# A change to a kernel

A Trainium2 kernel in raw Bass. Each change is traced through the code before it is run; then its result is given, and at the end why.

## The inputs

The reference program's inputs, by name, type and shape:

~~~text
L0_attn_hidden_states: float32 [1, 1024, 512]
L0_attn_wq: float32 [512, 512]
L0_attn_bq: float32 [512]
L0_attn_wk: float32 [512, 512]
L0_attn_bk: float32 [512]
L0_attn_wv: float32 [512, 512]
L0_attn_bv: float32 [512]
L0_attn_wl: float32 [512, 512]
L0_attn_bl: float32 [512]
L0_ffn_k0: bool [512, 512]
L0_ffn_s0: float32 []
L0_ffn_k1: bool [512, 512]
L0_ffn_s1: float32 []
L0_ffn_k2: bool [512, 512]
L0_ffn_s2: float32 []
L1_attn_Wq: float32 [512, 512]
L1_attn_Wk: float32 [512, 512]
L1_attn_Wv: float32 [512, 512]
L1_attn_Wo: float32 [512, 512]
L1_ffn_gate_w: float32 [16, 512]
L1_ffn_w_gate_up: float32 [16, 256, 512]
L1_ffn_w_down: float32 [16, 512, 128]
L1_ffn_shared_w_gate_up: float32 [1024, 512]
L1_ffn_shared_w_down: float32 [512, 512]
~~~

## The kernel

This version passes the check below. Parts that the changes do not touch are left out, as marked.

~~~python
from contextlib import ExitStack
import concourse.bass as bass
from concourse import mybir
F32 = mybir.dt.float32
F32R = mybir.dt.float32r
BF16 = mybir.dt.bfloat16
U8 = mybir.dt.uint8
U32 = mybir.dt.uint32
I32 = mybir.dt.int32
ALU = mybir.AluOpType
ACT = mybir.ActivationFunctionType
AX = mybir.AxisListType.X
P = 128
D = 512
DC = D // P
T = 1024 // P
G = 4
# ... lines 18 to 20 left out
E = 16
SE = 4
TOP = 2
NB = T * TOP + E - 1
WB, XB_, YB_ = 4, 4, 3
YG = 11
EPS = 1e-5
SCALE = HD ** -0.5
CONSTS = 5 * 16
# ... lines 30 to 40 stand in the diff
        self.number, self.taken = {}, 0
    def fill(self, pe, name):
        n, size = len(self.number), len(self.banks)
# ... lines 44 to 47 left out
        return self.banks[n % size]
    def filled(self, engine, name):
        n = self.number[name]
        engine.wait_ge(self.full, n + 1)
        return self.banks[n % len(self.banks)]
# ... lines 53 to 59 left out
def build(nc, x, wq, wk, wv, bias, k0, k1, k2, s0, s1, s2, aq, ak, av, ao, gate, experts, shared,
          rope_c, factor_c, table_c, out, xs, ys):
    with ExitStack() as ctx:
        def sb(name, shape, dt):
            return ctx.enter_context(nc.sbuf_tensor(name, shape, dt))
        def sem(name):
            return ctx.enter_context(nc.semaphore(name))
        banks = [ctx.enter_context(nc.psum_tensor(f"bank{i}", [P, 512], F32)) for i in range(8)]
        X = sb("X", [P, T, D], F32)
        W = sb("W", [P, 8, DC * D], F32R)
        XR = sb("XR", [P, 2 * DC * G * P], F32R)
        XT = XR[:, :].rearrange("p (a c n) -> p a c n", a=2, c=DC)
        RP = sb("RP", [P, 8192], F32R)
        FP = sb("FP", [P, 18432], F32)
# ... lines 74 to 88 left out
        before = sb("before", [P, P], BF16)
# ... lines 90 to 113 left out
        raw_c = [FP[:, a:a + DC * D] for a in (4096, 10752, 12800, 14848)]
# ... lines 115 to 122 left out
        co = FP[:, 13824:14336]
        XT2 = XR[:, 0:2048].rearrange("p (b a c n) -> p b a c n", b=2, a=2, c=DC)
# ... lines 125 to 137 left out
        rank, first, full, block_no = (table[:, a:b] for a, b in ((0, E), (E, E + E * E), (E + E * E, E + E * E + T),
                                                                 (E + E * E + T, TABLE)))
        lg, l2, tmp = (FP[:, 8704 + 128 * n:8832 + 128 * n].rearrange("p (t e) -> p t e", e=E) for n in range(3))
        oh, oslot = (FP[:, a:a + 256].rearrange("p (k t e) -> p k t e", k=TOP, e=E) for a in (9088, 9344))
        ranks = FP[:, 9600:9600 + (T + 1) * E].rearrange("p (t e) -> p t e", e=E)
        nblocks, base, ends = (FP[:, 9744 + E * n:9744 + E * (n + 1)] for n in range(3))
        over = FP[:, 9792:9920].rearrange("p (e k) -> p e k", k=T)
# ... lines 145 to 156 stand in the diff
        C = Ring(banks[4:6], sem("cbank_full"), sem("cbank_free"))
        S = Ring(banks[6:8], sem("sbank_full"), sem("sbank_free"))
        x_in = [sem(f"x_in{g}") for g in range(2)]
# ... lines 160 to 176 left out
        XBank = Ring(banks[0:1], sem("xtbank_full"), sem("xtbank_free"))
        YBank = Ring(banks[1:2], sem("ybank_full"), sem("ybank_free"))
        consts_in = sem("consts_in")
        bias_in = sem("bias_in")
        gate_in = sem("gate_in")
# ... lines 182 to 187 stand in the diff
        pool = sem("pool_step")
        small_ready = sem("small_ready")
# ... lines 190 to 193 left out
        x_ready = sem("x_ready")
# ... lines 195 to 212 left out
        logits_shifted = sem("logits_shifted")
        logits_exp = sem("logits_exp")
# ... lines 215 to 220 stand in the diff
            cur, prev = i % 3, (i - 1) % 3
            if i == 0:
                return cur, 0
            if prev < cur:
                return slice(prev, cur + 1, cur - prev), P
            return slice(cur, prev + 1, prev - cur), 0
        def halves(e):
            return [(W[:, 2 * e + a, 0:DC * 2 * P].rearrange("p (c g n) -> p c g n", c=DC, g=2),
                     W[:, 2 * e + a, DC * 2 * P:WCOLS]) for a in range(2)]
        def last_fill(k):
            return ("up", k, 1 if ITEMS[k][0] == "shared" else 0)
        item_of = {item[1]: k for k, item in enumerate(ITEMS) if item[0] == "block"}
        block = ctx.enter_context(nc.Block())
        @block.sync
        def _(sp):
            xin = x.rearrange("(g t p) n -> g p t n", g=2, p=P)
            sp.dma_start(biasf, bias.rearrange("(a b) n -> a b n", a=1)).then_inc(bias_in, 16)
            sp.dma_start(X[:, 0:G, :], xin[0]).then_inc(x_in[0], 16)
            for n, w in ((0, wq), (2, wv), (1, wk)):
                sp.dma_start(raw_a[n].rearrange("p (c n) -> p c n", c=DC), w.rearrange("(c p) n -> p c n", p=P)).then_inc(wa_in[n], 16)
            sp.dma_start(rope[:, :, :, :], rope_c.rearrange("(t p) a d -> p t a d", p=P)).then_inc(consts_in, 16)
            sp.dma_start(factor[:, :, :], factor_c).then_inc(consts_in, 16)
            for n, s in enumerate((s0, s1, s2)):
                sp.dma_start(scales[:, n:n + 1], s.broadcast_to([P, 1])).then_inc(consts_in, 16)
            sp.dma_start(X[:, G:T, :], xin[1]).then_inc(x_in[1], 16)
            for n, k in enumerate((k0, k1, k2)):
                if n >= 1:
                    sp.wait_ge(k_ready, 1 + (n - 1) * DC)
                sp.dma_start(kraw[:, :, :], k.rearrange("(c p) n -> p c n", p=P)).then_inc(k_in[n], 16)
            sp.wait_ge(zeros_ready, 1)
            for b in range(0, NB, 4):
                n = min(4, NB - b)
# ... lines 253 to 261 stand in the diff
                sp.dma_start(wblock[e % 2], shared[e]).then_inc(shared_in[e % 2], 16)
                if e == 1:
                    sp.dma_start(gates.rearrange("p (c e) -> p c e", c=DC), gate.rearrange("(c p) e -> p c e", p=P)).then_inc(gate_in, 16)
                    sp.dma_start(table, table_c).then_inc(gate_in, 16)
            def load_weights(b):
                if b < 2:
                    sp.wait_ge(we_split, b + 3)
                if b >= WB:
                    sp.wait_ge(down_done, item_of[b - WB] + 1)
                e = nc.sync.value_load(owner[0:1, b:b + 1], min_val=0, max_val=E - 1)
                sp.dma_start(wblock[b % WB], experts[bass.ds(e, 1), :, :].rearrange("a p n -> (a p) n")).then_inc(wblock_in[b % WB], 16)
            def load_tokens(b):
                if b >= XB_:
                    sp.wait_ge(XBank.full, b - XB_ + 1)
                sp.dma_start(xblock[:, b % XB_, :], xs[b * P:(b + 1) * P, :]).then_inc(xblock_in[b % XB_], 16)
            sp.wait_ge(owner_ready, 1)
            for b in range(WB - 1):
                load_weights(b)
            sp.wait_ge(scattered, 16 * TOP * T)
# ... lines 281 to 288 left out
            for t in range(T):
                sp.wait_ge(x_ready, 3 * T + t + 1)
                sp.dma_start(out[t * P:(t + 1) * P, :], X[:, t, :]).then_inc(out_done, 16)
            sp.wait_ge(out_done, 16 * T)
        @block.tensor
        def _(pe):
            def product(bank, terms):
                for n, (lhs, rhs) in enumerate(terms):
                    mm = nc.tensor.matmul(bank, lhs, rhs, start=(n == 0), stop=(n == len(terms) - 1))
                return mm
            def split_terms(lhs, rhs):
                return [t for lh, ll, rh, rl in zip(*lhs, *rhs) for t in ((lh, rh), (lh, rl), (ll, rh))]
            def transpose_row(name, src):
                b = V.fill(pe, name)
                for c in range(DC):
                    mm = nc.tensor.transpose(b[:, c * P:(c + 1) * P], src[:, c * P:(c + 1) * P], ident[:, :])
                mm.then_inc(V.full, 1)
            def tokens(j):
                return [[XT[:, a, c, j * P:(j + 1) * P] for c in range(DC)] for a in range(2)]
            def tokens2(b):
                return [[XT2[:, b, a, c, :] for c in range(DC)] for a in range(2)]
            def chunks(w):
                return [[m[:, c, :] for c in range(DC)] for m in w]
            pe.wait_ge(ident_ready, 2)
            for g in range(2):
# ... lines 314 to 318 left out
                def project(n):
                    pe.wait_ge(w_split, 1 + (0, 2, 1).index(n))
                    for j in range(G):
# ... lines 322 to 324 left out
                        product(b[:, :], terms + split_terms(tokens(j), chunks(wsplit(n)))).then_inc(A.full, 1)
                def to_heads(ring, n, src, count):
                    A.drained(pe, ("rows", g, n, G - 1))
                    for a in range(count // 4):
# ... lines 329 to 331 left out
                        mm.then_inc(ring.full, 1)
# ... lines 333 to 338 left out
                def scores(c):
                    b = C.fill(pe, ("scores", g, c))
                    for s in range(CH):
                        for j in range(G):
                            q = slice(32 * j, 32 * j + HD)
                            mm = nc.tensor.matmul(b[32 * j:32 * j + 32, s * H:(s + 1) * H], qT[q, c * CH + s, :],
                                                  kT[q, c * CH + s, :], start=True, stop=True)
                    mm.then_inc(C.full, 1)
                def values(c):
                    pe.wait_ge(pt_ready, g * NCH + c + 1)
                    b = S.fill(pe, ("values", g, c))
                    for s in range(CH):
                        for j in range(G):
                            q = slice(32 * j, 32 * j + 32)
                            mm = nc.tensor.matmul(b[q, s * HD:(s + 1) * HD], pT[q, c % 2, s, :],
                                                  vT[q, c * CH + s, :], start=True, stop=True)
                    mm.then_inc(S.full, 1)
                A.drained(pe, ("heads", g, 0, H // 4 - 1))
                V.drained(pe, ("heads", g, 1, H // 4 - 1))
                scores(0)
                scores(1)
# ... lines 360 to 374 stand in the diff
                    for m in range(4):
                        mm = nc.tensor.transpose(b[:, m * P:(m + 1) * P], cx[:, :, 4 * a + m], ident[:, :])
                    mm.then_inc(V.full, 1)
            def turn_x1(t):
                pe.wait_ge(x_ready, t + 1)
                transpose_row(("x1", t), X[:, t, :])
            def hidden(g, layer):
# ... lines 382 to 387 left out
                for o in range(DC):
                    b = A.fill(pe, ("hidden", g, layer, o))
                    product(b[:, :], [(K[layer][:, c, o * P:(o + 1) * P], src[:, a, c, :]) for c in range(DC) for a in range(2)])\
                        .then_inc(A.full, 1)
            def last_layer(g):
                pe.wait_ge(h_ready, (2 * g + 2) * DC)
                pe.wait_ge(k_ready, 1 + 2 * DC)
                for j in range(G):
                    b = V.fill(pe, ("ffn", g * G + j))
                    product(b[:, :], [(h2[g][:, a, c, j * P:(j + 1) * P], K[2][:, c, :]) for c in range(DC) for a in range(2)])\
                        .then_inc(V.full, 1)
# ... lines 399 to 402 left out
            turn_x1(G + 2)
            turn_x1(G + 3)
# ... lines 405 to 410 stand in the diff
                    b = A.fill(pe, name + (a,))
                    for m in range(4):
                        pr = 2 * (4 * a + m)
                        mm = nc.tensor.transpose(b[:, m * P:(m + 1) * P], src[:, pr:pr + 2, :], ident[:, :])
                    mm.then_inc(A.full, 1)
            def half(hh):
                return slice(KS * hh, KS * hh + KS)
            def turn_x(i):
                pe.wait_ge(x_ready, T + i + 1)
# ... lines 420 to 428 stand in the diff
            def stack_queries(i):
                pe.wait_ge(qsp_ready, i + 1)
                stack(("qstack", i), qsp[:, i % 2])
            def context_rows(i):
                for a in range(2):
                    pe.wait_ge(ctx_ready, 2 * i + a + 1)
                    b = V.fill(pe, ("context2", i, a))
                    for m in range(4):
                        mm = nc.tensor.transpose(b[:, m * P:(m + 1) * P], cT[:, (4 * a + m) * P:(4 * a + m + 1) * P], ident[:, :])
                    mm.then_inc(V.full, 1)
            def turn_context(i):
                V.drained(pe, ("context2", i, 1))
# ... lines 441 to 447 stand in the diff
                slots, m0 = window(i)
                n = P if i == 0 else 2 * P
# ... lines 450 to 456 left out
                mm.then_inc(V.full, 1)
            def key_scores(i, hg):
                r = half(hg % 2)
                for w in range(1 if i == 0 else 2):
# ... lines 461 to 465 left out
                    mm.then_inc(S.full, 1)
            def weigh(i, hg):
# ... lines 468 to 471 left out
                for m in range(4):
                    h = 8 * (hg // 2) + 2 * m + hg % 2
                    for w in range(nw):
                        mm = nc.tensor.matmul(C.banks[h // 16][32 * (h % 4):32 * (h % 4) + 32, (h // 4 % 4) * P:(h // 4 % 4 + 1) * P],
                                              vaug[:, (i - w) % 3, h, :], PT[:, hg % 2, w, m, :],
                                              start=(w == 0), stop=(w == nw - 1))
                mm.then_inc(weighed, 1)
            pe.wait_ge(pads_ready, 5)
# ... lines 480 to 486 stand in the diff
                    stack(("qmstack", i), qsp[:, i % 2])
                if last:
                    context_rows(i - 1)
                if following:
                    project2(i + 1, 1, V)
                    project2(i + 1, 2, A)
                if last:
                    turn_context(i - 1)
                if following:
                    project2(i + 1, 0, V)
                    stack_keys(i + 1)
                if last:
                    output(i - 1)
                if following:
                    stack_queries(i + 1)
            between(-1)
# ... lines 503 to 505 left out
            for i in range(T):
                between(i)
                A.drained(pe, ("qmstack", i, 3) if i == T - 1 else ("qstack", i + 1, 3))
                for hg in range(8):
                    key_scores(i, hg)
                    if i + 1 < T:
                        row_scores(i + 1, 2 * hg)
                        row_scores(i + 1, 2 * hg + 1)
# ... lines 514 to 527 stand in the diff
                product(b[0:E, :], split_terms([[gr[:, a, c, :] for c in range(DC)] for a in range(2)], x3)).then_inc(V.full, 1)
            V.drained(pe, ("logitsT", 1))
            b = V.fill(pe, "logits")
            for t in range(T):
                mm = nc.tensor.transpose(b[:, t * E:(t + 1) * E], lgT[:, t * P:(t + 1) * P], ident[0:E, 0:E])
            mm.then_inc(V.full, 1)
            def turn(b):
# ... lines 535 to 537 left out
                bank = XBank.fill(pe, ("xblock", b))
                for c in range(DC):
                    mm = nc.tensor.transpose(bank[:, c * P:(c + 1) * P], xblock[:, b % XB_, c * P:(c + 1) * P], ident[:, :])
                mm.then_inc(XBank.full, 1)
            def up(k):
                if ITEMS[k][0] == "shared":
                    _, g, e = ITEMS[k]
                    if g == 0:
                        pe.wait_ge(we_split, e + 1)
                    x3 = [[XT3[g][:, a, c, :] for c in range(DC)] for a in range(2)]
                    for part in range(2):
                        bank = A.fill(pe, ("up", k, part))
                        w = [[m[:, c, part, :] for c in range(DC)] for m, _ in halves(e)]
                        product(bank[:, :], split_terms(w, x3)).then_inc(A.full, 1)
                else:
# ... lines 553 to 555 left out
                    bank = A.fill(pe, ("up", k, 0))
# ... lines 557 to 559 left out
                    mm.then_inc(A.full, 1)
            def down(k):
                if ITEMS[k][0] == "shared":
                    _, g, e = ITEMS[k]
                    pe.wait_ge(act_ready, g * SE + e + 1)
                    if g == 1 and e == 0:
                        pe.wait_ge(acc_done, G)
# ... lines 567 to 572 left out
                    mm.then_inc(down_done, 1)
                else:
                    b = ITEMS[k][1]
                    A.drained(pe, ("up", k, 0))
                    bank = YBank.fill(pe, ("yblock", b))
                    product(bank[:, :], [(ab[:, k % 2, :], wblock[b % WB][:, DC * 2 * P:WCOLS])]).then_inc(down_done, 1)
            for k in range(len(ITEMS)):
# ... lines 580 to 582 left out
                if k == 0:
# ... lines 584 to 589 left out
                    nc.tensor.matmul(b, onesb[:, :], picked[:, T:T + 1, :].broadcast_to([P, T + 1, E]), start=False, stop=True)\
                        .then_inc(V.full, 1)
# ... lines 592 to 595 left out
        def _(v):
# ... lines 597 to 601 left out
            def tt(o, a, b, op):
                return nc.vector.tensor_tensor(o, a, b, op)
            def tile_parts(j):
                return [XT[:, a, :, j * P:(j + 1) * P] for a in range(2)]
            def split_xt(name, parts):
                b = V.take(v, name)[:, :].rearrange("p (c n) -> p c n", c=DC)
                hi, lo = parts
                own(nc.vector.tensor_copy(hi, b))
                tt(lo, b, hi.bitcast(F32), ALU.subtract).then_inc(V.free, 1)
            highs = [0]
            def low_xt(name, parts):
                b = V.take(v, name)[:, :].rearrange("p (c n) -> p c n", c=DC)
                hi, lo = parts
                highs[0] += 1
                v.wait_ge(xt_high, highs[0])
                tt(lo, b, hi.bitcast(F32), ALU.subtract).then_inc(V.free, 1)
# ... lines 618 to 620 left out
            def normalise(tiles, batch):
                v.wait_ge(std_ready, batch + 1)
                own(nc.vector.reciprocal(rstd[:, tiles], std[:, tiles]))
                for t in range(tiles.start, tiles.stop):
                    nc.vector.tensor_scalar(X[:, t, :], X[:, t, :], mv[:, t, 0:1], rstd[:, t:t + 1],
                                            ALU.subtract, ALU.mult).then_inc(x_ready, 1)
            def low_part(n, slot, raw):
                v.wait_ge(w_high, n + 1)
                tt(W[:, 2 * slot + 1, :], raw, W[:, 2 * slot, :].bitcast(F32), ALU.subtract).then_inc(w_split, 1)
            nc.vector.memset(epst[:, :], EPS).then_inc(small_ready, 1)
            v.wait_ge(bias_ready, 1)
            tt(biasr[:, 1, :, :], biasf, biasr[:, 0, :, :].bitcast(F32), ALU.subtract).then_inc(bias_ready, 1)
            nc.vector.memset(ones[:, :].bitcast(F32), 1.0).then_inc(bias_ready, 1)
            for g in range(2):
                if g == 0:
# ... lines 636 to 640 left out
                    nc.vector.tensor_scalar(K[0][:, :, :], kraw[:, :, :], 2.0, -1.0, ALU.mult, ALU.add).then_inc(k_ready, 1)
                    v.wait_ge(consts_in, CONSTS)
                    for n in (1, 2):
                        v.wait_ge(k_in[n], 16)
                        for c in range(DC):
                            nc.vector.tensor_scalar(K[n][:, c, :], kraw[:, c, :], factor[:, 0, c:c + 1], factor[:, 1, c:c + 1],
                                                    ALU.mult, ALU.subtract).then_inc(k_ready, 1)
# ... lines 648 to 652 left out
                def shift(c):
# ... lines 654 to 657 left out
                    tt(sc[:, c % 2], b, small[:, 0, :].rearrange("p (s a) -> p s a", a=1).broadcast_to([P, CH, H]), ALU.subtract)\
                        .then_inc(C.free, 1)
                def weights(c):
                    v.wait_ge(expd, g * NCH + c + 1)
                    own(nc.vector.tensor_reduce(small[:, 1, :], sc[:, c % 2], AX, ALU.add))
                    if c >= 2:
                        S.drained(v, ("values", g, c - 2))
                    own(nc.vector.reciprocal(small[:, 2 + c % 2, :], small[:, 1, :]))
                    nc.vector.transpose(pT[:, c % 2], sc[:, c % 2]).then_inc(pt_ready, 1)
                def contexts(c):
                    b = S.take(v, ("values", g, c))[:, 0:CH * HD].rearrange("p (s d) -> p s d", d=HD)
                    tt(cx[:, c * CH:(c + 1) * CH, :], b,
                       small[:, 2 + c % 2, :].rearrange("p (s a) -> p s a", a=1).broadcast_to([P, CH, HD]), ALU.mult).then_inc(S.free, 1)
                shift(0)
                for c in range(NCH):
                    if c + 1 < NCH:
                        shift(c + 1)
# ... lines 675 to 682 stand in the diff
                for a in range(HD // 4):
                    b = V.take(v, ("context", g, a))[:, :].rearrange("p (m j h) -> p j h m", m=4, j=G)
                    for j in range(G):
                        xv = X[:, g * G + j, :].rearrange("p (h d) -> p h d", d=HD)[:, :, 4 * a:4 * a + 4]
                        ins = tt(xv, xv, b[:, j], ALU.add)
# ... lines 688 to 692 left out
                for t in range(tiles.start, tiles.stop):
                    ins = stats(t)
                    if t < tiles.stop - 1:
# ... lines 696 to 699 left out
            def hidden_low(g, layer):
                dst = (h1, h2)[layer][g]
                for o in range(DC):
                    A.drained(v, ("hidden", g, layer, o))
                    tt(dst[:, 1, o, :], hf[:, o % 2, :], dst[:, 0, o, :].bitcast(F32), ALU.subtract).then_inc(h_ready, 1)
            def split_x1(j):
                split_xt(("x1", G + j), [x1T[1][:, a, :, j * P:(j + 1) * P] for a in range(2)])
            def ffn_out(g):
                for j in range(G):
                    t = g * G + j
                    b = V.take(v, ("ffn", t))
                    nc.vector.scalar_tensor_tensor(X[:, t, :], b[:, :], scales[:, 2:3], X[:, t, :], ALU.mult, ALU.add)\
# ... lines 712 to 718 left out
                normalise(slice(g * G, g * G + G), 2 + g)
# ... lines 720 to 723 left out
            split_x1(2)
            split_x1(3)
            low_part(3, 0, raw_c[0])
# ... lines 727 to 736 stand in the diff
                o = dst.rearrange("p (h d) -> p h d", d=HD)
                r = rt.rearrange("p (h d) -> p h d", d=HD)
# ... lines 739 to 744 left out
                tt(r, b, cos, ALU.mult).then_inc(dve, 1)
                tt(o[:, :, 0:k], b[:, :, k:HD], sin[:, :, 0:k], ALU.mult).then_inc(dve, 1)
                steps[0] += 2
                tt(o[:, :, k:HD], b[:, :, 0:k], sin[:, :, k:HD], ALU.mult).then_inc(V.free, 1)
                V.drained(v, name)
                tt(dst, dst, rt, ALU.add).then_inc(done, 1)
            def keys_low(i):
                v.wait_ge(k_high, i + 1)
                tt(ksp[:, :, HD:2 * HD], kf.rearrange("p (h d) -> p h d", d=HD), ksp[:, :, 0:HD], ALU.subtract).then_inc(ksp_ready, 1)
# ... lines 754 to 760 left out
            def context_out(i):
                v.wait_ge(weighed, 8 * (i + 1))
                for a in range(2):
                    nc.vector.tensor_copy(cT[:, a * 512:(a + 1) * 512], C.banks[a][:, :]).then_inc(ctx_ready, 1)
            def context_divided(i):
                for a in range(2):
                    b = V.take(v, ("context2", i, a))[:, :].rearrange("p (h r) -> p h r", r=32)
                    r = hsum[:, a, :].rearrange("p (h r) -> p h r", r=1)
                    own(nc.vector.reciprocal(r, b[:, :, HD:HD + 1]))
                    tt(co[:, a * 256:(a + 1) * 256].rearrange("p (h d) -> p h d", d=HD), b[:, :, 0:HD], r.broadcast_to([P, 16, HD]),
                       ALU.mult).then_inc(V.free, 1)
            def add_output(i):
                b = V.take(v, ("wo", i))
                tt(X[:, i, :], X[:, i, :], b[:, :], ALU.add).then_inc(V.free, 1)
                V.drained(v, ("wo", i))
                ins = stats(i)
                if i < T - 2:
                    ins.then_inc(dve, 1)
                    steps[0] += 1
                else:
                    ins.then_inc(stats_ready, 1)
            def between(i):
# ... lines 783 to 789 stand in the diff
                if following:
                    rotate(i + 1, 1, kf, k_turned)
                    keys_low(i + 1)
                if last:
                    split_xt(("co", i - 1), [XT2[:, 1, a] for a in range(2)])
                if following:
                    rotate(i + 1, 0, qf, q_turned)
                    queries_low(i + 1)
                if last:
                    add_output(i - 1)
            def row_maxima(i):
# ... lines 801 to 809 left out
                tt(q[:, :, 3 * HD + 1:3 * HD + 2], m, q[:, :, 3 * HD:3 * HD + 1], ALU.subtract).then_inc(max_ready, 1)
            def shared_low(e):
                v.wait_ge(we_high, e + 1)
                tt(W[:, 2 * e + 1, 0:WCOLS], wblock[e % 2], W[:, 2 * e, 0:WCOLS].bitcast(F32), ALU.subtract).then_inc(we_split, 1)
            between(-1)
            row_maxima(0)
            for i in range(T):
                between(i)
                if i + 1 < T:
                    row_maxima(i + 1)
# ... lines 820 to 836 stand in the diff
                form = "p (a n) -> p a n" if axis == 1 else "p (n a) -> p n a"
                return vec.rearrange(form, a=1).broadcast_to(shape)
            b = V.take(v, "logits")
            nc.vector.tensor_copy(lg, b[:, 0:T * E].rearrange("p (t e) -> p t e", e=E)).then_inc(V.free, 1)
            V.drained(v, "logits")
            def best(src, one, mx):
                own(nc.vector.tensor_reduce(tiny[:, mx, :], src, AX, ALU.max))
                own(tt(tmp, src, spread(tiny[:, mx, :], 2, [P, T, E]), ALU.is_equal))
                own(tt(tmp, tmp, spread(rank, 1, [P, T, E]), ALU.mult))
                own(nc.vector.tensor_reduce(tiny[:, 2, :], tmp, AX, ALU.max))
                own(tt(one, tmp, spread(tiny[:, 2, :], 2, [P, T, E]), ALU.is_equal))
            best(lg, oh[:, 0], 0)
            own(nc.vector.scalar_tensor_tensor(l2, oh[:, 0], -BIG, lg, ALU.mult, ALU.add))
            best(l2, oh[:, 1], 1)
            tt(picked[:, 0:T, :], oh[:, 0], oh[:, 1], ALU.add).then_inc(picked_ready, 1)
            tt(tiny[:, 3, :], tiny[:, 1, :], tiny[:, 0, :], ALU.subtract).then_inc(logits_shifted, 1)
            def place():
                b = V.take(v, "ranks")
                nc.vector.tensor_copy(ranks, b[:, 0:(T + 1) * E].rearrange("p (t e) -> p t e", e=E)).then_inc(V.free, 1)
                V.drained(v, "ranks")
                own(tt(over, spread(ranks[:, T, :], 2, [P, E, T]), spread(full, 1, [P, E, T]), ALU.is_gt))
                own(nc.vector.tensor_reduce(nblocks, over, AX, ALU.add))
                own(tt(firsts, first.rearrange("p (e f) -> p e f", f=E), spread(nblocks, 1, [P, E, E]), ALU.mult))
                own(nc.vector.tensor_reduce(base, firsts, AX, ALU.add))
                own(nc.vector.scalar_tensor_tensor(ranks[:, 0:T, :], spread(base, 1, [P, T, E]), float(P), ranks[:, 0:T, :], ALU.mult, ALU.add))
                for k in range(TOP):
                    own(tt(oslot[:, k], oh[:, k], ranks[:, 0:T, :], ALU.mult))
                own(nc.vector.tensor_reduce(slotf, oslot, AX, ALU.add))
                nc.vector.tensor_copy(slots[:, :, :], slotf).then_inc(slots_ready, 1)
                own(tt(ends, base, nblocks, ALU.add))
                own(tt(passed, spread(ends[0:1, :], 1, [1, NB, E]), spread(block_no[0:1, :], 2, [1, NB, E]), ALU.is_le))
                own(nc.vector.tensor_reduce(ownf, passed, AX, ALU.add))
                nc.vector.tensor_scalar(owner[0:1, 0:NB], ownf, float(E - 1), None, ALU.min).then_inc(owner_ready, 1)
                v.wait_ge(logits_exp, 1)
# ... lines 871 to 880 stand in the diff
                    nc.vector.scalar_tensor_tensor(X[:, t, :], gathered[:, (TOP * t + k) % YG, :], share[:, k, t:t + 1], X[:, t, :],
                                                   ALU.mult, ALU.add).then_inc(combined, 1)
                    v.wait_ge(combined, TOP * t + k + 1)
            nshared = 0
            for k, item in enumerate(ITEMS):
                if item == ("shared", 0, SE - 1):
                    shared_low(SE - 1)
                if k + 1 < len(ITEMS) and ITEMS[k + 1][0] == "block":
                    b = ITEMS[k + 1][1]
                    bank = XBank.take(v, ("xblock", b))[:, :].rearrange("p (c n) -> p c n", c=DC)
                    if b >= 2:
                        A.filled(v, ("up", item_of[b - 2], 0))
                    nc.vector.tensor_copy(xbT[:, b % 2], bank).then_inc(XBank.free, 1)
                v.wait_ge(silu_done, k + 1)
                if item[0] == "shared":
                    bank = A.filled(v, ("up", k, 1))
# ... lines 897 to 899 left out
                    tt(ac, sg[:, k % 2, :], bank[:, :], ALU.mult).then_inc(A.free, 2)
                    A.drained(v, ("up", k, 1))
                    if k >= 2:
                        v.wait_ge(down_done, k - 1)
                    own(nc.vector.tensor_copy(ah[:, k % 2, 0, :], ac))
                    tt(ah[:, k % 2, 1, :], ac, ah[:, k % 2, 0, :].bitcast(F32), ALU.subtract).then_inc(act_ready, 1)
                else:
                    bank = A.filled(v, ("up", k, 0))
                    v.wait_ge(down_done, k - 1)
                    tt(ab[:, k % 2, :], sg[:, k % 2, 0:P], bank[:, P:2 * P], ALU.mult).then_inc(A.free, 1)
                if k == 0:
# ... lines 911 to 925 stand in the diff
                    if j < G - 1:
                        ins.then_inc(dve, 1)
                        steps[0] += 1
                ins.then_inc(stats_ready, 1)
                normalise(slice(g * G, g * G + G), 6 + g)
        @block.scalar
        def _(s):
            steps = [0]
            def act(o, i, func, **kw):
                return nc.scalar.activation(o, i, func, **kw)
            def high_part(n, slot, raw, arrived):
                s.wait_ge(arrived, 16)
                act(W[:, 2 * slot, :], raw, ACT.Copy).then_inc(w_high, 1)
            def roots(tiles, batch):
                s.wait_ge(stats_ready, batch + 1)
                act(std[:, tiles], mv[:, tiles, 1], ACT.Sqrt, bias=epst[:, 0:1]).then_inc(std_ready, 1)
            def high_xt(name, hi):
                b = V.filled(s, name)[:, :].rearrange("p (c n) -> p c n", c=DC)
                act(hi, b, ACT.Copy).then_inc(xt_high, 1)
            s.wait_ge(bias_in, 16)
            act(biasr[:, 0, :, :], biasf, ACT.Copy).then_inc(bias_ready, 1)
# ... lines 947 to 951 left out
            for g in range(2):
                def rows_out(n):
                    for j in range(G):
                        b = A.take(s, ("rows", g, n, j))
                        if n == 2:
                            act(vrow[:, :, j, :], b[:, :].rearrange("p (h d) -> p d h", d=HD), ACT.Copy).then_inc(A.free, 1)
                        else:
                            act(qkrow[:, :, j, 0:HD], b[:, :].rearrange("p (h d) -> p h d", d=HD), ACT.Copy).then_inc(A.free, 1)
# ... lines 960 to 965 left out
                s.wait_ge(w_split, 3)
                for a in range(H // 4):
                    b = A.take(s, ("heads", g, 0, a))
                    act(qT[:, :, 4 * a:4 * a + 4].rearrange("p s h -> p h s"), b[:, :].rearrange("p (h s) -> p h s", h=4),
                        ACT.Copy).then_inc(A.free, 1)
# ... lines 971 to 995 left out
            def between(i):
                if i >= 0:
                    for a in range(4):
                        b = A.take(s, ("qmstack", i, a))
                        act(qM[:, 4 * a:4 * a + 4, :], b[:, :].rearrange("p (m k) -> p m k", m=4), ACT.Copy).then_inc(A.free, 1)
                if i + 1 == T:
                    return
                n = i + 1
                q = qsp[:, n % 2].rearrange("p h (a r) -> p h a r", r=HD)
                k = ksp.rearrange("p h (a r) -> p h a r", r=HD)
                s.wait_ge(k_turned, n + 1)
                act(k[:, :, 0:3:2, :].bitcast(F32R), kf.rearrange("p (h a r) -> p h a r", a=1, r=HD).broadcast_to([P, H, 2, HD]), ACT.Copy)\
                    .then_inc(k_high, 1)
                b = A.take(s, ("qkv", n, 2))
                act(vaug[:, n % 3, :, 0:HD], b[:, :].rearrange("p (h d) -> p h d", d=HD), ACT.Copy).then_inc(A.free, 1)
                for a in range(4):
                    b = A.take(s, ("kstack", n, a))
                    act(kS[:, 4 * a:4 * a + 4, n % 3, :], b[:, :].rearrange("p (m k) -> p m k", m=4), ACT.Copy).then_inc(A.free, 1)
                s.wait_ge(q_turned, n + 1)
                act(q[:, :, 0:2, :].bitcast(F32R), qf.rearrange("p (h a r) -> p h a r", a=1, r=HD).broadcast_to([P, H, 2, HD]), ACT.Copy)\
                    .then_inc(q_high, 1)
                for a in range(4):
                    b = A.take(s, ("qstack", n, a))
                    act(qS[:, 4 * a:4 * a + 4, :], b[:, :].rearrange("p (m k) -> p m k", m=4), ACT.Copy).then_inc(A.free, 1)
            def shared_high(e):
                s.wait_ge(shared_in[e % 2], 16 * (e // 2 + 1))
                act(W[:, 2 * e, 0:WCOLS], wblock[e % 2], ACT.Copy).then_inc(we_high, 1)
            s.wait_ge(pads_ready, 5)
            s.wait_ge(zeroed, 16 * ((NB + 3) // 4))
            between(-1)
            for i in range(T):
                between(i)
                if i == T - 1:
                    roots(slice(0, T - 1), 4)
                for hg in range(8):
                    n = 8 * i + hg
                    if n >= 2:
                        s.wait_ge(weighed, n - 1)
                    for w in range(1 if i == 0 else 2):
                        b = S.take(s, ("keyscores", i, hg, w))
# ... lines 1036 to 1044 stand in the diff
            act(tiny[:, 3, :], tiny[:, 3, :], ACT.Exp).then_inc(logits_exp, 1)
            for k, item in enumerate(ITEMS):
                bank = A.filled(s, ("up", k, 0))
                n = D if item[0] == "shared" else P
# ... lines 1049 to 1054 stand in the diff
                    if b >= YB_:
                        s.wait_ge(yblock_out[b % YB_], 16 * (b // YB_))
                    act(yblock[:, b % YB_, :], YBank.banks[0][:, :], ACT.Copy).then_inc(YBank.free, 1)
            for g in range(2):
                roots(slice(g * G, g * G + G), 6 + g)
        @block.gpsimd
        def _(p):
# ... lines 1062 to 1072 left out
            for k, (base, step) in enumerate(((0, -1), (-1, 1), (0, -1))):
# ... lines 1074 to 1080 left out
            p.wait_ge(w_split, 4)
            nc.gpsimd.memset(qsp[:, :, :, 3 * HD:KS], 0.0).then_inc(pads_ready, 1)
            nc.gpsimd.memset(ksp[:, :, 3 * HD:3 * HD + 2], -1.0).then_inc(pads_ready, 1)
# ... lines 1084 to 1089 stand in the diff
                    for w in range(nw):
                        S.drained(p, ("keyscores", i, hg, w))
                        pt = PT[:, hg % 2, w]
# ... lines 1093 to 1099 left out
            p.wait_ge(zeroed, 16 * ((NB + 3) // 4))
            p.wait_ge(slots_ready, 1)
            for t in range(T):
                for k in range(TOP):
                    nc.gpsimd.indirect_dma_start(xs, bass.IndirectOffsetOnAxis(slots[:, k, t:t + 1], 0), X[:, t, :], None).then_inc(scattered, 16)
            for b in range(NB):
                YBank.drained(p, ("yblock", b))
                nc.gpsimd.dma_start(ys[b * P:(b + 1) * P, :], yblock[:, b % YB_, :]).then_inc(yblock_out[b % YB_], 16)
            for r in range(YB_):
                p.wait_ge(yblock_out[r], 16 * len(range(r, NB, YB_)))
# ... lines 1110 to 1158 left out
        args.append(nc.dram_tensor(name, (NB * P, D), _mybir.dt.from_np(np.dtype("float32")), kind="Internal").ap())
# ... lines 1160 to 1162 left out
~~~

## The check

Each version is built for the chip and then run in the instruction-level simulator with its race detector on. The run must end, and the outputs must be finite and agree with the reference within bounds. A version can fail by a data race, a semaphore race, a deadlock, NaN or inf, wrong values, a read of memory that it has not written, or a refusal by the build. The simulator fills memory that was never written with NaN and refuses most reads of bytes that still belong to an earlier tile.

## Change 1, to the kernel above

~~~diff
--- before.py
+++ after.py
@@ -30,11 +30,11 @@
 BIG = 1e30
 CH = 16
 NCH = P // CH
+AHEAD = 2
 WCOLS = DC * 2 * P + D
 TABLE = E + E * E + T + NB
-ITEMS = ([("shared", 0, e) for e in range(SE)] + [("block", b) for b in range(12)] + [("shared", 1, 0)]
-         + [("block", b) for b in range(12, 22)] + [("shared", 1, 1)] + [("block", b) for b in range(22, NB)]
-         + [("shared", 1, e) for e in range(2, SE)])
+ITEMS = ([("shared", 0, e) for e in range(SE)] + [("shared", 1, 0)] + [("block", b) for b in range(NB)]
+         + [("shared", 1, e) for e in range(1, SE)])
 class Ring:
     def __init__(self, banks, full, free):
         self.banks, self.full, self.free = banks, full, free
@@ -145,12 +145,13 @@
         firsts = FP[:, 9920:10176].rearrange("p (e f) -> p e f", f=E)
         passed = FP[0:1, 10176:10176 + NB * E].rearrange("p (b e) -> p b e", e=E)
         ownf = FP[0:1, 10688:10688 + NB]
+        held = FP[:, 12288:14336].rearrange("p (j n) -> p j n", j=G)
         lgT = FP[0:E, 10816:10816 + T * P]
         slotf = FP[:, 10752:10768].rearrange("p (k t) -> p k t", k=TOP)
         tiny = FP[:, 10768:10808].rearrange("p (a t) -> p a t", t=T)
-        XT3 = [XT, RP[:, 0:4096].rearrange("p (a c n) -> p a c n", a=2, c=DC)]
-        ah = RP[:, 4096:6144].rearrange("p (b a n) -> p b a n", b=2, a=2)
-        gr = RP[:, 6144:6144 + 2 * DC * E].rearrange("p (a c e) -> p a c e", a=2, c=DC)
+        XT3 = [RP[:, a:a + 4096].rearrange("p (a c n) -> p a c n", a=2, c=DC) for a in (4096, 0)]
+        ah = XR[:, 0:2048].rearrange("p (b a n) -> p b a n", b=2, a=2)
+        gr = XR[:, 2048:2048 + 2 * DC * E].rearrange("p (a c e) -> p a c e", a=2, c=DC)
         zeros = RP[:, 6144:8192].bitcast(F32)
         V = Ring(banks[0:2], sem("vbank_full"), sem("vbank_free"))
         A = Ring(banks[2:4], sem("abank_full"), sem("abank_free"))
@@ -182,6 +183,7 @@
         out_done = sem("out_done")
         w_high = sem("w_high")
         w_split = sem("w_split")
+        wo_split = sem("wo_split")
         k_ready = sem("k_ready")
         dve = sem("dve_step")
         act_step = sem("act_step")
@@ -215,6 +217,7 @@
         act_ready = sem("act_ready")
         down_done = sem("down_done")
         acc_done = sem("acc_done")
+        x_summed = sem("x_summed")
         def wsplit(n):
             return (W[:, 2 * n, :].rearrange("p (c n) -> p c n", c=DC), W[:, 2 * n + 1, :].rearrange("p (c n) -> p c n", c=DC))
         def window(i):
@@ -253,9 +256,10 @@
                 sp.dma_start(xs[b * P:(b + n) * P, :].rearrange("(b p) n -> p b n", p=P),
                              zeros.rearrange("p (b n) -> p b n", b=4)[:, 0:n, :]).then_inc(zeroed, 16)
             sp.wait_ge(x_ready, T)
-            for n, w in enumerate((aq, ak, av, ao)):
+            for n, w in enumerate((ak, av, aq, ao)):
                 sp.dma_start(raw_c[n].rearrange("p (c n) -> p c n", c=DC), w.rearrange("(c p) n -> p c n", p=P)).then_inc(wc_in[n], 16)
-            sp.wait_ge(w_split, 7)
+            sp.wait_ge(w_split, 6)
+            sp.wait_ge(wo_split, 1)
             for e in range(SE):
                 if e >= 2:
                     sp.wait_ge(we_split, e - 1)
@@ -360,15 +364,15 @@
                 for c in range(NCH):
                     if c + 2 < NCH:
                         scores(c + 2)
-                    values(c)
-                    if c >= NCH - G:
-                        j = c - (NCH - G)
+                    if AHEAD <= c < AHEAD + G:
+                        j = c - AHEAD
                         if g == 0:
                             pe.wait_ge(x_in[1], 16)
                             transpose_row(("x", G + j), X[:, G + j, :])
                         else:
                             pe.wait_ge(x_ready, j + 1)
                             transpose_row(("x1", j), X[:, j, :])
+                    values(c)
                 S.drained(pe, ("values", g, NCH - 1))
                 for a in range(HD // 4):
                     b = V.fill(pe, ("context", g, a))
@@ -405,6 +409,8 @@
             hidden(1, 0)
             last_layer(0)
             hidden(1, 1)
+            pe.wait_ge(x_ready, T + 1)
+            transpose_row(("x2", 0), X[:, 0, :])
             last_layer(1)
             def stack(name, src):
                 for a in range(4):
@@ -420,9 +426,10 @@
                 transpose_row(("x2", i), X[:, i, :])
             def project2(i, n, ring):
                 V.drained(pe, ("x2", i))
-                pe.wait_ge(w_split, 4 + n)
+                place = (1, 2, 0).index(n)
+                pe.wait_ge(w_split, 4 + place)
                 b = ring.fill(pe, ("qkv", i, n))
-                product(b[:, :], split_terms(tokens2(0), chunks(wsplit(n)))).then_inc(ring.full, 1)
+                product(b[:, :], split_terms(tokens2(0), chunks(wsplit(place)))).then_inc(ring.full, 1)
             def stack_keys(i):
                 pe.wait_ge(ksp_ready, i + 1)
                 stack(("kstack", i), ksp)
@@ -441,7 +448,7 @@
                 transpose_row(("co", i), co)
             def output(i):
                 V.drained(pe, ("co", i))
-                pe.wait_ge(w_split, 7)
+                pe.wait_ge(wo_split, 1)
                 b = V.fill(pe, ("wo", i))
                 product(b[:, :], split_terms(tokens2(1), chunks(wsplit(3)))).then_inc(V.full, 1)
             def row_scores(i, f):
@@ -480,7 +487,7 @@
             pe.wait_ge(masks_ready, 6)
             def between(i):
                 last, following = i >= 1, i + 1 < T
-                if following:
+                if 0 <= i and following:
                     turn_x(i + 1)
                 if 0 <= i < T:
                     pe.wait_ge(max_ready, i + 1)
@@ -514,14 +521,21 @@
                     if hg >= 1:
                         weigh(i, hg - 1)
                 weigh(i, 7)
-            between(T)
+            def turn_x3(*tiles):
+                for t in tiles:
+                    pe.wait_ge(x_ready, 2 * T + t + 1)
+                    transpose_row(("x3", t), X[:, t, :])
+            context_rows(T - 1)
+            turn_x3(0, 1)
+            turn_context(T - 1)
+            turn_x3(2, 3)
+            output(T - 1)
+            turn_x3(4, 5, 6)
             acc = banks[4:8]
-            for g in range(2):
-                for j in range(G):
-                    pe.wait_ge(x_ready, 2 * T + g * G + j + 1)
-                    transpose_row(("x3", g * G + j), X[:, g * G + j, :])
             pe.wait_ge(gate_ready, 2)
             for g in range(2):
+                if g == 1:
+                    turn_x3(T - 1)
                 V.drained(pe, ("x3", g * G + G - 1))
                 x3 = [[XT3[g][:, a, c, :] for c in range(DC)] for a in range(2)]
                 b = V.fill(pe, ("logitsT", g))
@@ -675,8 +689,8 @@
                     weights(c)
                     if c >= 1:
                         contexts(c - 1)
-                    if c >= NCH - G:
-                        j = c - (NCH - G)
+                    if AHEAD <= c < AHEAD + G:
+                        j = c - AHEAD
                         split_xt(("x", G + j) if g == 0 else ("x1", j), tile_parts(j))
                 contexts(NCH - 1)
                 tiles = slice(g * G, g * G + G)
@@ -727,10 +741,10 @@
             hidden_low(1, 0)
             ffn_out(0)
             hidden_low(1, 1)
+            split_xt(("x2", 0), [XT2[:, 0, a] for a in range(2)])
             low_part(4, 1, raw_c[1])
             ffn_out(1)
             low_part(5, 2, raw_c[2])
-            low_part(6, 3, raw_c[3])
             def rotate(i, n, dst, done):
                 name = ("qkv", i, n)
                 b = V.take(v, name)[:, :].rearrange("p (h d) -> p h d", d=HD)
@@ -783,7 +797,7 @@
                 last, following = i >= 1, i + 1 < T
                 if last:
                     context_out(i - 1)
-                if following:
+                if 0 <= i and following:
                     split_xt(("x2", i + 1), [XT2[:, 0, a] for a in range(2)])
                 if last:
                     context_divided(i - 1)
@@ -820,17 +834,26 @@
             normalise(slice(0, T - 1), 4)
             for e in range(SE - 1):
                 shared_low(e)
-            between(T)
-            normalise(slice(T - 1, T), 5)
+            def low_x3(*tiles):
+                for t in tiles:
+                    low_xt(("x3", t), [XT3[t // G][:, a, :, t % G * P:(t % G + 1) * P] for a in range(2)])
             v.wait_ge(gate_in, 32)
             gv = gates.rearrange("p (c e) -> p c e", c=DC)
             nc.vector.tensor_copy(gr[:, 0], gv).then_inc(gate_ready, 1)
             v.wait_ge(gate_ready, 1)
             tt(gr[:, 1], gv, gr[:, 0].bitcast(F32), ALU.subtract).then_inc(gate_ready, 1)
             nc.vector.memset(picked[:, T, :], 0.0).then_inc(picked_ready, 1)
-            for t in range(T):
-                low_xt(("x3", t), [XT3[t // G][:, a, :, t % G * P:(t % G + 1) * P] for a in range(2)])
+            context_out(T - 1)
+            context_divided(T - 1)
+            low_x3(0, 1)
+            split_xt(("co", T - 1), [XT2[:, 1, a] for a in range(2)])
+            low_x3(2, 3)
+            add_output(T - 1)
+            low_x3(4, 5, 6)
+            normalise(slice(T - 1, T), 5)
             for g in range(2):
+                if g == 1:
+                    low_x3(T - 1)
                 b = V.take(v, ("logitsT", g))
                 nc.vector.tensor_copy(lgT[:, g * D:(g + 1) * D], b[0:E, :]).then_inc(V.free, 1)
             def spread(vec, axis, shape):
@@ -871,10 +894,10 @@
                 own(nc.vector.tensor_scalar(tiny[:, 4, :], tiny[:, 3, :], 1.0, None, ALU.add))
                 own(nc.vector.reciprocal(share[:, 0, :], tiny[:, 4, :]))
                 own(tt(share[:, 1, :], tiny[:, 3, :], share[:, 0, :], ALU.mult))
-            def collect(g):
+            def collect(g, sums):
                 for j in range(G):
                     t = g * G + j
-                    tt(X[:, t, :], X[:, t, :], banks[4 + j][:, :], ALU.add).then_inc(acc_done, 1)
+                    tt(X[:, t, :], X[:, t, :], sums[j], ALU.add).then_inc(x_summed, 1)
             def combine(t):
                 v.wait_ge(tile_gathered[t], 16 * TOP)
                 for k in range(TOP):
@@ -911,15 +934,16 @@
                     place()
                 if item == ("block", 3):
                     v.wait_ge(scattered, 16 * TOP * T)
-                    v.wait_ge(down_done, SE)
-                    collect(0)
+                    v.wait_ge(acc_done, G)
+                    collect(0, [held[:, j, :] for j in range(G)])
+                    v.wait_ge(x_summed, G)
             for g in range(2):
                 for j in range(G):
                     combine(g * G + j)
                 if g == 1:
                     v.wait_ge(down_done, len(ITEMS))
-                    collect(1)
-                    v.wait_ge(acc_done, T)
+                    collect(1, [bank[:, :] for bank in banks[4:8]])
+                    v.wait_ge(x_summed, T)
                 for j in range(G):
                     t = g * G + j
                     ins = stats(t)
@@ -1036,9 +1060,11 @@
                         act(PT[:, hg % 2, w], b[:, :].rearrange("p (m q) -> p m q", m=4), ACT.Exp, scale=SCALE).then_inc(S.free, 1)
                     if i == T - 1 and hg % 2 == 1 and hg // 2 < SE - 1:
                         shared_high(hg // 2)
+            for t in range(G):
+                high_xt(("x3", t), XT3[0][:, 0, :, t * P:(t + 1) * P])
             roots(slice(T - 1, T), 5)
-            for t in range(T):
-                high_xt(("x3", t), XT3[t // G][:, 0, :, t % G * P:(t % G + 1) * P])
+            for t in range(G, T):
+                high_xt(("x3", t), XT3[1][:, 0, :, t % G * P:(t % G + 1) * P])
             V.drained(s, ("wo", T - 1))
             shared_high(SE - 1)
             s.wait_ge(logits_shifted, 1)
@@ -1049,6 +1075,10 @@
                 if k >= 2:
                     A.drained(s, last_fill(k - 2))
                 act(sg[:, k % 2, 0:n], bank[:, 0:n], ACT.Silu).then_inc(silu_done, 1)
+                if k == SE:
+                    s.wait_ge(down_done, SE)
+                    for j in range(G):
+                        act(held[:, j, :], banks[4 + j][:, :], ACT.Copy).then_inc(acc_done, 1)
                 if k >= 1 and ITEMS[k - 1][0] == "block":
                     b = ITEMS[k - 1][1]
                     s.wait_ge(down_done, k)
@@ -1084,6 +1114,8 @@
             nc.gpsimd.memset(ksp[:, :, 3 * HD + 2:KS], 0.0).then_inc(pads_ready, 1)
             nc.gpsimd.memset(vaug[:, :, :, HD + 1:32], 0.0).then_inc(pool, 1)
             nc.gpsimd.memset(vaug[:, :, :, HD:HD + 1], 1.0).then_inc(pads_ready, 1)
+            p.wait_ge(w_high, 7)
+            nc.gpsimd.tensor_tensor(W[:, 7, :], raw_c[3], W[:, 6, :].bitcast(F32), ALU.subtract).then_inc(wo_split, 1)
             for i in range(T):
                 for hg in range(8):
                     nw = 1 if i == 0 else 2
~~~

### Trace

1. Hunks in order.
 - ITEMS is reordered: shared(0,0..3), shared(1,0), blocks 0..30, shared(1,1..3). AHEAD=2 is added.
 - `held` = FP 12288:14336. XT3[0] moves to RP 4096:8192, `ah` to XR 0:2048, `gr` to XR 2048:2176.
 - New semaphores are `wo_split` and `x_summed`.
 - Sync: weight order becomes ak, av, aq, ao; the w_split target is 6 plus `wo_split` 1.
 - Tensor: the x/x1 transposes move to c=2..5, and x2 tile 0 goes before `last_layer(1)`. `project2` uses `place`, and the tail interleaves context, co, wo and x3 on V.
 - Vector: matching moves; `low_part(6)` is removed; `collect` takes `sums`.
 - Scalar: high_xt for tiles 0..3 goes before `roots(...,5)`, and at k==SE banks 4..7 are copied to `held`.
 - GpSimd: one subtraction makes W[:,7].

2. Weight order. raw_c[0]=ak, [1]=av, [2]=aq. `(1, 2, 0).index(n)` gives n=1→0, n=2→1, n=0→2, so keys, values and queries find slots 0, 1, 2. `low_part(3..5)` bring w_split to 4, 5, 6, and `pe.wait_ge(w_split, 4 + place)` asks for 4, 5, 6. The printed waits for 7 are replaced by `wo_split`. Agreed.

3. Does the Pool subtraction have its inputs? `p.wait_ge(w_high, 7)` is the count that `low_part(6)` asked for (n+1 with n=6). Both operands and the output are SBUF with 2048 columns each, so GpSimd never touches PSUM. PE reads slot 3 only after `pe.wait_ge(wo_split, 1)`. The sync queue overwrites raw areas through wblock only after `sp.wait_ge(wo_split, 1)`. All five pads_ready increments precede this wait in the Pool stream, so PE and ACT are not held by it through pads_ready. What is lost is that Vector itself ran this low part ahead of the first `rotate`. If kf, qf or rt lay in FP 14848:16896 there would be a race. Their definitions are left out, as is the guard on ACT's slot 3 write.

4. First-layer attention, NCH=8. PE issues x transposes at c=2,3,4,5 before `values(c)`; Vector takes them at the same c after `contexts(c - 1)`. At c=2 PE does scores(4), which needs shift(2), done by Vector in its c=1 trip. The transpose needs V free, and the heads entries were drained beforehand. Vector `contexts(1)` needs values(1), already issued. At c=4 the V slot needs j=0 taken, done by Vector at c=2. No cycle. XT is overwritten earlier, yet every projection of that g precedes scores(0) on PE, whose result Vector has consumed; PE matmuls complete in program order by the Trainium skill's TensorE page. For g=1, x_ready j+1 is needed at c=j+2. The printed Vector loop holds no normalise, so tiles 0..3 cannot be waiting inside it.

5. x2 tile 0. PE: `hidden(1, 1)`, wait x_ready T+1=9, transpose, `last_layer(1)`. Vector: `ffn_out(0)`, which ends with `normalise(..., 2 + g)` and gives 9..12, then `hidden_low(1, 1)`, then the split, then `ffn_out(1)`. V order x2, then ffn 4..7, is equal on both sides. The T+1 increment comes before `hidden_low(1, 1)`, which PE has already fed, so no deadlock. `between(-1)` skips both the turn and the split through `0 <= i`. The write lands in XR 0:1024 while `last_layer(1)` may read h2[1]. Whether h2[1] lies in XR is in omitted lines; x1 group 0 in XT was read earlier.

6. Tail order on V. PE fills: context2(7,0), context2(7,1), x3 0, 1, co, x3 2, 3, wo, x3 4, 5, 6, logitsT 0, x3 7, logitsT 1, logits. Vector takes: context_divided's two, low 0, 1, co, low 2, 3, add_output, low 4, 5, 6, logitsT 0, low 7, logitsT 1, logits. Identical. x_ready: `normalise(slice(0, T - 1), 4)` reaches 2T+7=23, enough for tile 6. Tile 7 wants 24, from `normalise(slice(T - 1, T), 5)`, before `low_x3(T - 1)`.

7. ACT in the tail: high 0..3, roots batch 5, high 4..7. roots needs stats_ready 6: add_output(6) gives 5 and add_output(7) gives 6. The latter runs after low 2, 3, whose highs ACT has already done. Low 4 then waits xt_high for ACT's next high, and normalise follows with std_ready 6. No cycle. ACT and Vector do not read one V bank together, because `low_xt` waits for xt_high and the slot is refilled only after V.free.

8. New homes. x3 0 on V means both `context_rows` waits passed, hence weighed reached 64, so PE's attention reads are finished before ACT writes RP 4096:8192. `zeros` in that range is covered by `s.wait_ge(zeroed, ...)`. `ah` in XR overwrites the co half, last read by output(7); Vector took wo and then A's up result, so that read is over. `gr` starts at column 2048, just past XT2 (0:2048), size 128. It is written before attention ends, and whether another buffer occupies XR 2048:2176 is omitted. The gate operands come under `v.wait_ge(gate_in, 32)`, issued by sync at e==1 without waiting on this code.

9. ITEMS by hand. NB=31, len=39, item_of[b]=5+b. shared(1,0) is k=4=SE. ACT at k=4: Silu increments silu_done to 5, then it waits down_done 4, copies banks 4..7, acc_done=4. PE down(4) waits act_ready 5 and acc_done 4. Does down(3) depend on ACT past this wait? It needs act_ready 4, from Vector k=3, which needs silu_done 4. Even if up(5) precedes down(3) in the omitted loop, its A bank is freed by Vector at k=4 with silu_done 5. No cycle. At k=5 ACT finds item 4 shared, so it copies no yblock.

10. `held`: ACT reads 512 fp32 per bank, one bank per copy, after down_done 4; PE rewrites only after acc_done 4, so there is no bank collision. Vector at k=8 waits acc_done 4 before reading, then x_summed 4. collect(1) waits down_done 39 and reads the banks, x_summed 8=T. The skill's Vector page warns that same-engine reads need a semaphore; x_summed supplies it before combine and stats. `held` overlaps `co` at 13824:14336, but PE's transpose of co precedes the down work. It ends below lgT's conflict: lgT stops at 11840. wblock, yblock and gathered addresses are omitted.

11. Shared weights: slots 0..2 are overwritten for e=0..2 during i=7, after the last project2, and slot 3 waits `V.drained(s, ("wo", T - 1))`. load_weights(0) and (1) want we_split 3 and 4, given by the shared_low calls. For b=4 it waits down_done 6, which is block 0's item 5 plus one.

12. Weighing. No printed line yields a fault; every count and ring order closes. The riskiest new access is ACT's copy of banks 4..7 between the two shared groups, closed by `pe.wait_ge(acc_done, G)`. The remaining exposure is aliasing in omitted definitions (h2[1] against XR, kf/qf/rt against raw_c[3], `gr` at XR 2048:2176, `held` against the block buffers); it would show as a data race or as wrong values. The forecast is a pass.

Verdict before the run: it passes the check (chance of passing: 70 in 100).

### Result

The version passed the check.

## Why change 1 passed

A near version failed with a data race:

~~~text
RaceCondition: Single-core race (core 0)
WRITE(FP) without proper synchronization with prior op READ(FP) which is DVE instruction #276, but this WRITE is only synchronized with DVE instructions through #270. The current op is SDMA packets on HWDGE queue of SP (qSPDynamicHW) engines 0,1,2,3,4,5,6,7,8,9,10,11,12,13,14,15 (#26 on engine 0).
Prior Instruction I-8105 : DVE TensorTensor wait:S[w_high]>=6 out=[dt.float32r@W_set+10240:[[16384, 128], [1, 2048]]] in=[dt.float32@FP_set+12800:[[18432, 128], [1, 2048]], dt.float32@W_set+8192:[[16384, 128], [1, 2048]]] op=AluOpType.subtract  update:S[w_split]++1
[cut]
~~~

From that version to this one:

~~~diff
--- before.py
+++ after.py
@@ -259,4 +259,5 @@
             for n, w in enumerate((ak, av, aq, ao)):
                 sp.dma_start(raw_c[n].rearrange("p (c n) -> p c n", c=DC), w.rearrange("(c p) n -> p c n", p=P)).then_inc(wc_in[n], 16)
+            sp.wait_ge(w_split, 6)
             sp.wait_ge(wo_split, 1)
             for e in range(SE):
~~~

The easiest break is the reuse of the raw weight area in FP. Before the change, Vector ran all the low parts, and `sp.wait_ge(w_split, 7)` proved that the earlier ones had also finished reading. Now `low_part(5, 2, raw_c[2])` is Vector's last, and the fourth subtraction runs on Pool and signals `wo_split`. Pool's printed waits there are `p.wait_ge(w_split, 4)` and `p.wait_ge(w_high, 7)`. Neither implies w_split 6, because ACT's seventh high copy is not printed as waiting for that Vector read. The expert loads therefore need both `sp.wait_ge(w_split, 6)` and `sp.wait_ge(wo_split, 1)`.

The near version had only the second. Its message names the Vector subtraction with `S[w_high]>=6`, reading FP+12800 (`raw_c[2]`) and W_set+8192 and writing W_set+10240: exactly `low_part(5, ...)`. The SP queue write was ordered only through DVE #270, and the read is #276. The write is likely a `wblock` load from the loop after the waits; the wblock address is left out. The added line orders it after the sixth w_split increment.

The deciding rule, from the code and the message: a DMA may overwrite a buffer only after the engine that issues it knows the reads of all engines complete, here through `w_split` 6 and `wo_split` 1, which also imply ACT's reads. The simulator pass settles nothing about the chip.

The trace in hindsight. The forecast was right. Step 1 recorded both replacement counts, 6 and `wo_split`. Step 2 is false where it says "The printed waits for 7 are replaced by `wo_split`": that holds for the PE wait in `output`, but the SP wait became `sp.wait_ge(w_split, 6)` together with `sp.wait_ge(wo_split, 1)`. No step asked whether `wo_split` alone covers Vector's last read of `raw_c[2]`. Step 3 credited only `wo_split` for the overwrite.

Step 8 is false: "issued by sync at e==1 without waiting on this code"; those loads follow the changed `sp.wait_ge(w_split, 6)` and `sp.wait_ge(wo_split, 1)`. Step 10 is false: "It ends below lgT's conflict"; `held` starts at 12288, 448 columns above lgT's end at 11840.

Steps 3, 5, 8 and 10 left aliasing open on omitted definitions: kf, qf and rt against raw_c[3], h2[1] against XR, XR 2048:2176, and `held` against block buffers. The pass settles these for the simulator's check only.

To carry over. When one of several reads of a reused buffer moves to another engine, check that the overwriting DMA is ordered, directly or through another engine's count, after the last reader on each engine, and that the new semaphore is not taken to imply the old count.
